# A change to a kernel

A Trainium2 kernel in raw Bass. Each change is traced through the code before it is run; then its result is given, and at the end why.

## The inputs

From the reference program:

~~~python
kernel_name = 'mk_dlrm_tower_d1_rec_r8_bd5c98'
~~~

The reference program's inputs, by name, type and shape:

~~~text
dense_ctx: float32 [2048, 16]
ids: int32 [2048, 26]
tbl_0: float32 [125000, 32]
tbl_1: float32 [1250, 32]
tbl_2: float32 [125000, 32]
tbl_3: float32 [12500, 32]
tbl_4: float32 [1250, 32]
tbl_5: float32 [125000, 32]
tbl_6: float32 [12500, 32]
tbl_7: float32 [12500, 32]
tbl_8: float32 [12500, 32]
tbl_9: float32 [1000, 32]
tbl_10: float32 [12500, 32]
tbl_11: float32 [1250, 32]
tbl_12: float32 [1000, 32]
tbl_13: float32 [12500, 32]
tbl_14: float32 [1250, 32]
tbl_15: float32 [125000, 32]
tbl_16: float32 [1000, 32]
tbl_17: float32 [1000, 32]
tbl_18: float32 [1250, 32]
tbl_19: float32 [1250, 32]
tbl_20: float32 [125000, 32]
tbl_21: float32 [1250, 32]
tbl_22: float32 [1250, 32]
tbl_23: float32 [1000, 32]
tbl_24: float32 [125000, 32]
tbl_25: float32 [1250, 32]
W_top1: float32 [272, 512]
b_top1: float32 [512]
W_top2: float32 [512, 256]
b_top2: float32 [256]
W_top3: float32 [256, 1]
L0_rec_W1: float32 [128, 26, 26]
L0_rec_b1: float32 [128]
L0_rec_W2: float32 [128, 128, 26]
L0_rec_b2: float32 [128]
~~~

## The kernel

This version passes the check below. Parts that the changes do not touch are left out, as marked.

~~~python
import concourse.bass as bass
from concourse import mybir
from contextlib import ExitStack
F32 = mybir.dt.float32
ALU = mybir.AluOpType
ACT = mybir.ActivationFunctionType
F16 = mybir.dt.float16
BF16 = mybir.dt.bfloat16
P = 128
TOKENS, FIELDS, EMB, DENSE = 2048, 26, 32, 16
H1, H2, TOP1, TOP2 = 128, 128, 512, 256
TILES = TOKENS // P
TILES_PER_BLOCK = 2
BLOCKS = TILES // TILES_PER_BLOCK
BLOCK = TILES_PER_BLOCK * P
G = P // EMB
STEPS = P // G
# ... lines 18 to 28 stand in the diff
LARGE = FIELDS - NSMALL
PER8, PER10 = 8, 10
SMALL_PARTS = ROWS8 // PER8
assert SMALL_PARTS * PER10 == ROWS10
SMALL_BLOCKS8, SMALL_BLOCKS10 = N8 * PER8, N10 * PER10
SMALL_CHUNKS = SMALL_BLOCKS8 + SMALL_BLOCKS10
SPLITS = 3
LAST_BLOCK = BLOCKS - 1
NA, NB_, NC = 8, 9, 9
# ... lines 38 to 42 left out
WITHIN = WITHIN_BC + NA * (NA + 1) // 2
CROSS = NA * NB_
MIXED = NA + NB_
FIRST = WITHIN + 1
SECOND = CROSS + MIXED
COLS = FIRST + SECOND
ONE = FIELDS
FIELDS1 = FIELDS + 1
# ... lines 51 to 56 stand in the diff
WID_B = FIELDS - B0
ROW_C = ROW_B + NB_ * WID_B
PAIRS = ROW_C + NC * NC
W = PAIRS + 1
GRAM_FIELDS = P // MIXED
# ... lines 62 to 65 left out
FOLDED = 3
UNFOLDED = NC - FOLDED
SHARES = UNFOLDED // FOLDED
FOLD = CROSS // SHARES
# ... lines 70 to 72 left out
DENSE_PAIRS = [(a, b) for a in range(SPLITS) for b in range(SPLITS) if a + b < 2 * SPLITS - 2]
STACK = len(DENSE_PAIRS)
W2_PARTS = (0, 4, 10, 18, FIELDS)
VEC_B1, VEC_B2, VEC_TOP1, VEC_TOP2, VEC_TOP3 = 0, 1, 2, 2 + TOP1 // P, 2 + (TOP1 + TOP2) // P
VECTORS = 2 + (TOP1 + 2 * TOP2) // P
def build(nc, dense, ids, tables, w_top1, w_top2, w1, w2, vectors, ids_small, rows_small, out):
    ctx = ExitStack()
    with ctx:
        def sb(name, shape, dt=F32):
            return ctx.enter_context(nc.sbuf_tensor(name, shape, dt))
        def sem(name):
            return ctx.enter_context(nc.semaphore(name))
        ids_all = sb("ids_all", [P, TILES, FIELDS], mybir.dt.int32)
        rows = [sb(f"rows{i}", [P, FIELDS * EMB]) for i in range(2)]
        raw = sb("raw", [P, STEPS, FIELDS])
        sums_flat = sb("sums", [P, FIELDS1 * W])
# ... lines 89 to 106 stand in the diff
        early = pairs[0].rearrange("p t c -> p (t c)")
        small_rows = early[:, 0:SMALL_CHUNKS * EMB]
        dense_rows = early[:, SMALL_CHUNKS * EMB:SMALL_CHUNKS * EMB + TILES * DENSE].rearrange(
# ... lines 110 to 112 left out
        at = TOKENS // 2
        top1_dense = early[0:DENSE, at:at + TOP1]
        at += TOP1
        top_parts = early[0:DENSE, at:at + SPLITS * TOP1 // 2].bitcast(BF16).rearrange("p (s n) -> p s n", n=TOP1)
        weights1 = sb("weights1", [P, FIELDS1, P])
        gram = sb("gram", [P, BLOCK])
        weights2 = sb("weights2", [P, SLOTS, P])
# ... lines 120 to 133 stand in the diff
        wide1 = late[:, 0:FIELDS1 * FIRST].rearrange("p (j c) -> p j c", c=FIRST)
        wide2 = sb("wide2", [P, SLOTS, ROWS2])
        w1_rows = wide2[:, :, :].rearrange("p c r -> p (c r)")[:, 0:FIELDS * FIELDS]
        w2_t = weights1[:, 0:FIELDS, :]
        dense_t = sb("dense_t", [P, TOKENS], BF16)
        dense_w = sb("dense_w", [P, TOP1], BF16)
        identity_b = sb("identity_b", [P, P], BF16)
        y_now = late[0:1, 8 * BLOCK:9 * BLOCK]
# ... lines 142 to 152 stand in the diff
        diag_cleared = sem("diag_cleared")
        diag_ones = sem("diag_ones")
# ... lines 155 to 160 stand in the diff
        consts_ready = sem("consts_ready")
        pair_w_ready = sem("pair_w_ready")
        pair_w_raw = sem("pair_w_raw")
# ... lines 164 to 166 left out
        wide_ready = sem("wide_ready")
        wide_own = sem("wide_own")
# ... lines 169 to 177 left out
        triples_done = sem("triples_done")
        triples_copied = sem("triples_copied")
# ... lines 180 to 182 left out
        small_split = sem("small_split")
        ids_int_loaded = sem("ids_int_loaded")
        ids_half_ready = sem("ids_half_ready")
        onehot_ready = sem("onehot_ready")
        look_done = sem("look_done")
        look_added = sem("look_added")
        gram_ready = sem("gram_ready")
        folded = sem("folded")
        z_done = sem("z_done")
        z_copied = sem("z_copied")
        mlp_done = sem("mlp_done")
        mlp_copied = sem("mlp_copied")
        y_stored = sem("y_stored")
        dense_jobs = [range(t, t + 4) for t in range(0, TILES, 4)]
        wide1_jobs = [range(j, min(j + 4, FIELDS1)) for j in range(0, FIELDS1, 4)]
        wide2_jobs = [range(j, min(j + 4, SLOTS)) for j in range(0, SLOTS, 4)]
        SUMS_FROM = 0
        DENSE_FROM = SUMS_FROM + FIELDS
# ... lines 201 to 218 stand in the diff
        PIECES = 4
        TENS_BY = (4, 6, 8, 9, 10)
        assert NA // 2 + PIECES == PER8 and TENS_BY[-1] == PER10
        HALF_STEPS = G + 1 + NB_ + NA + PIECES
        def pair_column(l0, d):
            return OFF_A[d] if l0 == A0 else OFF_BC[d] + (NC - d) * (l0 == C0)
        def pair_run(c0, num, row, wid, n, d):
            return sums[:, c0:c0 + num, row + d:row + d + (wid + 1) * (n - d - 1) + 1:wid + 1]
        def through(i, q, each, more=0):
            return i * (TILES_PER_BLOCK * each) + (q * each + more)
        def columns(q):
            q %= TILES_PER_BLOCK
            return slice(P * q, P * (q + 1))
        def columns_first(q):
            q %= TILES_PER_BLOCK
            return slice(BLOCK + P * q, BLOCK + P * (q + 1))
        def wait_for(eng, semaphore, value):
            if not isinstance(value, int) or value > 0:
                eng.wait_ge(semaphore, value)
        block = ctx.enter_context(nc.Block())
        @block.sync
        def _(sp):
            def load_ids(k):
                sp.dma_start(ids_int[:, :], ids_small[k:k + 1, :].broadcast_to([P, NSMALL * P])
                             ).then_inc(ids_int_loaded, 16)
            def load_w2(n):
                lo, hi = W2_PARTS[n:n + 2]
# ... lines 246 to 252 stand in the diff
            sp.dma_start(small_rows, rows_small).then_inc(small_rows_loaded, 16)
            for n in range(1, len(W2_PARTS) - 1):
                load_w2(n)
# ... lines 256 to 262 stand in the diff
            sp.wait_ge(top_split, 2 * SPLITS - 1)
            for n, (_a, b) in enumerate(DENSE_PAIRS):
                sp.dma_start(dense_w[DENSE * n:DENSE * (n + 1), :], top_parts[:, b, :]).then_inc(dense_w_loaded, 16)
            sp.wait_ge(ids_half_ready, 3)
            load_ids(3)
            def store_y(t):
                sp.wait_ge(mlp_copied, (t + 1) * RESULTS)
                sp.dma_start(out.rearrange("n o -> o n")[:, P * t:P * (t + 1)],
# ... lines 271 to 277 stand in the diff
                                     trip2[FOLD * x:FOLD * (x + 1), UNFOLDED + n, cols]).then_inc(folded, 16)
                for c in range(GRAM_FIELDS):
                    sp.dma_start(gram[MIXED * c:MIXED * (c + 1), cols],
                                 trip2[CROSS:SECOND, c, cols]).then_inc(gram_ready, 16)
# ... lines 282 to 287 stand in the diff
                if t > 0:
                    store_y(t - 1)
            store_y(TILES - 1)
            sp.wait_ge(y_stored, 16 * TILES)
# ... lines 292 to 310 left out
        def _(dve):
            def set_ones(n):
                for h in (n, n + 1):
                    nc.vector.memset(pairs[h][:, :, WITHIN:FIRST], 1.0).then_inc(ones_ready, 1)
                    nc.vector.memset(pairs[h][:, :, COLS:PADDED], 0.0).then_inc(ones_ready, 1)
# ... lines 316 to 321 stand in the diff
            nc.vector.tensor_copy(identity_b[:, :], identity[:, :]).then_inc(identity_b_ready, 1)
            dve.wait_ge(w1_loaded, 16)
            lm = w1_rows.rearrange("p (l m) -> p l m", m=FIELDS)
# ... lines 325 to 330 left out
            dve.wait_ge(vecs_loaded, 16)
            nc.vector.tensor_copy(pair_w[:, PAIRS:W], vecs[:, VEC_B1:VEC_B1 + 1]).then_inc(pair_w_ready, 1)
            dve.wait_ge(pair_w_raw, 3)
            for l0, n, wid, at in ((A0, NA, FIELDS, 0), (B0, NB_, WID_B, ROW_B), (C0, NC, NC, ROW_C)):
                first = l0 * (FIELDS + 1)
# ... lines 336 to 341 left out
            def step(ins):
                steps[0] += 1
                ins.then_inc(wide_step, 1)
# ... lines 345 to 347 left out
            def add_wide1(groups):
                for second in (False, True):
                    for l0, n, row, wid, others in groups:
                        for c0, num, base, per_l, lo, by in others:
                            for d in range(n - second):
                                e = d + second
                                at = pair_column(l0, e)
                                first = (l0 * W + per_l * e if second else (l0 + e) * W) + base
# ... lines 356 to 379 left out
            def make_wide2():
# ... lines 381 to 410 left out
                nc.vector.tensor_scalar(bias[:, :], vecs[:, VEC_B2:VEC_B2 + 1], float(EMB), None, ALU.mult).then_inc(wide_ready, 1)
# ... lines 412 to 421 left out
            def split_dense():
                dve.wait_ge(dense_loaded, 16)
                at = 0
                for a in range(SPLITS):
                    num = sum(pair[0] == a for pair in DENSE_PAIRS)
# ... lines 427 to 435 left out
            def split_top():
                dve.wait_ge(small_loaded, 16 * SMALL_LOADS)
# ... lines 438 to 444 left out
            def await_ids(i, q, more):
                dve.wait_ge(ids_half_ready, through(i, q, 1, more + 1))
            def find_eight(i, q, more, buf, a, onehots=later_onehots):
                if a == 0 and onehots is later_onehots:
                    wait_for(dve, look_done, through(i, q, 2, 2 * more - 1))
                nc.vector.tensor_scalar(
                    onehots[0][:, a].rearrange("p f n -> p (f n)"), ids_half[buf][:, 0:N8 * P],
                    row_of[0:SMALL_PARTS, a:a + 1], None, ALU.is_equal).then_inc(onehot_ready, 1)
            def find_ten(i, q, more, buf, a, onehots=later_onehots):
                if a == 0 and onehots is later_onehots:
                    wait_for(dve, look_done, through(i, q, 2, 2 * more))
                nc.vector.tensor_scalar(
                    onehots[1][:, a].rearrange("p f n -> p (f n)"), ids_half[buf][:, N8 * P:NSMALL * P],
                    row_of[0:SMALL_PARTS, PER8 + a:PER8 + a + 1], None, ALU.is_equal).then_inc(onehot_ready, 1)
            def find_rows(i, q, more, buf, onehots=later_onehots):
                await_ids(i, q, more)
                for a in range(PER8):
# ... lines 462 to 475 stand in the diff
                nc.vector.transpose(raw[:, :, :].rearrange("p t f -> p f t"),
                                    rows[q % 2][:, :].rearrange("p (f t) -> p f t", t=EMB)
# ... lines 478 to 493 stand in the diff
                    nc.vector.tensor_copy(dst[:, :, FIRST + CROSS:COLS], x[:, :, A0:C0]).then_inc(half_ready, 1)
                    for d in range(NB_):
# ... lines 496 to 509 left out
                    for n in range(PIECES):
                        at = slice(HALF // PIECES * n, HALF // PIECES * (n + 1))
# ... lines 512 to 516 left out
                        if find and h == 0:
                            find_eight(i, q, 2, q % 2, NA // 2 + n)
# ... lines 519 to 526 stand in the diff
            split_small()
            find_rows(0, 1, 0, 1, second_onehots)
# ... lines 529 to 535 stand in the diff
            dve.wait_ge(diag_ones, 2 * G)
            product_tile(0, 0, look=False, find=False)
            make_wide1((C0,))
# ... lines 539 to 545 stand in the diff
            product_tile(LAST_BLOCK, 0, find=False)
            product_tile(LAST_BLOCK, 1, look=False, find=False)
        @block.tensor
        def _(pe):
            pe.wait_ge(identity_ready, 1)
            def take_bank(n):
                if n >= len(ring):
                    pe.wait_ge(ring_emptied, n - len(ring) + 1)
                return ring[n % len(ring)]
            def look_up(i, q, more, group):
                num, per, first = ((N8, PER8, 0), (N10, PER10, SMALL_BLOCKS8))[group]
                pe.wait_ge(onehot_ready, through(i, q, ONEHOTS, more * ONEHOTS + (PER8 if group == 0 else ONEHOTS)))
                wait_for(pe, look_added, through(i, q, 2, 2 * more + group))
                for f in range(num):
# ... lines 560 to 566 stand in the diff
            def look_up_early(k, group):
                num, per, first = ((N8, PER8, 0), (N10, PER10, SMALL_BLOCKS8))[group]
                pe.wait_ge(small_split, 2 * SPLITS - 1)
                pe.wait_ge(onehot_ready, k * ONEHOTS + (PER8 if group == 0 else ONEHOTS))
                for f in range(num):
# ... lines 572 to 578 stand in the diff
                ins.then_inc(look_done, 1)
            pe.wait_ge(pair_w_ready, 4)
# ... lines 581 to 589 left out
            def first_weights_by_feature():
                pe.wait_ge(wide_ready, 1)
                pe.wait_ge(wide_own, OWN_COPIES)
                for n, job in enumerate(wide1_jobs):
                    bank = take_bank(WIDE1_FROM + n)
                    for x, j in enumerate(job):
                        ins = nc.tensor.transpose(bank[0:FIRST, P * x:P * (x + 1)], wide1[:, j, :], identity[:, :])
                    ins.then_inc(ring_filled, 1)
            def second_weights_by_feature():
                pe.wait_ge(wide_ready, 2)
                pe.wait_ge(ring_emptied, WIDE2_FROM)
                for n, job in enumerate(wide2_jobs):
                    bank = take_bank(WIDE2_FROM + n)
                    for x, j in enumerate(job):
                        ins = nc.tensor.transpose(bank[0:ROWS2, P * x:P * (x + 1)], wide2[:, j, :], identity[:, :])
                    ins.then_inc(ring_filled, 1)
                pe.wait_ge(small_loaded, 16 * SMALL_LOADS)
            def dense_by_feature():
                pe.wait_ge(dense_split, 2 * SPLITS - 1)
                pe.wait_ge(identity_b_ready, 1)
                for n, job in enumerate(dense_jobs):
                    pe.wait_ge(ring_emptied, DENSE_FROM + max(n - 1, 0))
                    for x, t in enumerate(job):
                        ins = nc.tensor.matmul(acc_mlp[n % 2][:, P * x:P * (x + 1)],
# ... lines 614 to 638 stand in the diff
                ins.then_inc(triples_done, 1)
# ... lines 640 to 646 stand in the diff
                                     start=(j == 0), stop=False)
            def sum_cross(i, q):
                cols = columns(q)
                pe.wait_ge(folded, through(i, q + 1, 16 * FOLDED * SHARES))
                for c in range(UNFOLDED):
                    ins = nc.tensor.matmul(acc_z[:, cols], weights2[0:FULL, c, :], trip2[0:FULL, c, cols],
                                           start=False, stop=(c == UNFOLDED - 1))
                ins.then_inc(z_done, 1)
            def sum_cross_unfolded():
                cols = columns(-1)
                for c in range(NC):
                    ins = nc.tensor.matmul(acc_z[:, cols], weights2[0:CROSS, c, :], trip2[0:CROSS, c, cols],
                                           start=False, stop=(c == NC - 1))
                ins.then_inc(z_done, 1)
            def sum_pairs(i, q):
                cols = columns(q)
                pe.wait_ge(gram_ready, through(i, q + 1, 16 * NC))
                pe.wait_ge(z_copied, through(i, q, 2, 1))
                nc.tensor.matmul(acc_z[:, columns_first(q)], weights1[0:FIRST, ONE, :], trip1[0:FIRST, ONE, cols],
                                 start=True, stop=False)
                nc.tensor.matmul(acc_z[:, columns_first(q)], weights2[0:GRAM, SLOT_GRAM, :], gram[0:GRAM, cols],
                                 start=False, stop=False)
                nc.tensor.matmul(acc_z[:, columns_first(q)], weights2[0:ALL2, ONE1, :], trip2[0:ALL2, NC, cols],
                                 start=False, stop=True).then_inc(z_done, 1)
            def mlp_result(i, q, r):
                cols = columns(q)
                def copied(n):
                    return through(i, q, RESULTS, n)
                acc = acc_mlp[r % 2]
                if r < RES1:
                    if r == 0:
                        pe.wait_ge(z_copied, through(i, q, 2, 2))
                    wait_for(pe, mlp_copied, copied(max(r - 1, 0)))
                    chunk = slice(P * r, P * (r + 1))
                    nc.tensor.matmul(acc[:, cols], top1[:, 0, chunk], z[:, 0, cols], start=True, stop=False)
                    nc.tensor.matmul(acc[:, cols], top1[:, 1, chunk], z[:, 1, cols], start=False, stop=False)
                    ins = nc.tensor.matmul(acc[:, cols], dense_w[:, chunk],
                                           dense_t[:, bass.ds(through(i, q, P), P)], start=False, stop=True)
                elif r < RES1 + RES2:
                    pe.wait_ge(mlp_copied, copied(RES1))
                    m = r - RES1
                    for k in range(RES1):
                        ins = nc.tensor.matmul(acc[:, cols], top2[:, k, P * m:P * (m + 1)], hid1[:, k, cols],
                                               start=(k == 0), stop=(k == RES1 - 1))
# ... lines 691 to 743 stand in the diff
                for q in range(TILES_PER_BLOCK):
                    tile(i, q)
            for q in range(TILES_PER_BLOCK):
# ... lines 747 to 752 left out
        def _(act):
# ... lines 754 to 756 left out
            def convert_ids(i, q, more):
                buf = (q + more) % 2
                act.wait_ge(ids_int_loaded, through(i, q, 16, 16 * more + 16))
                wait_for(act, onehot_ready, through(i, q, ONEHOTS, ONEHOTS * (more - 1)))
                nc.scalar.copy(ids_half[buf][:, :], ids_int[0:SMALL_PARTS, :]).then_inc(ids_half_ready, 1)
            act.wait_ge(consts_ready, 2)
            for h in range(2):
                nc.scalar.copy(diag[h].rearrange("p t j g -> p (t j g)"),
                               zero_one[:, 0:1].broadcast_to([P, HALF * FIELDS1 * G])).then_inc(diag_cleared, 1)
            act.wait_ge(diag_cleared, 2)
            for h in range(2):
                for g in range(G):
                    lanes = slice(EMB * g, EMB * (g + 1))
                    nc.scalar.copy(diag[h][lanes, :, ONE, g],
                                   zero_one[lanes, 1:2].broadcast_to([EMB, HALF])).then_inc(diag_ones, 1)
# ... lines 772 to 775 left out
            for j in range(FIELDS):
# ... lines 777 to 779 left out
                nc.scalar.copy(sums[:, j, :], bank[:, 0:W]).then_inc(ring_emptied, 1)
# ... lines 781 to 786 left out
            def second_weights_by_feature():
# ... lines 788 to 792 left out
                act.wait_ge(small_loaded, 16 * SMALL_LOADS)
            def dense_by_feature():
                for n in range(len(dense_jobs)):
                    act.wait_ge(ring_filled, DENSE_FROM + n + 1)
                    nc.scalar.copy(dense_t[:, 4 * P * n:4 * P * (n + 1)], acc_mlp[n % 2][:, :]).then_inc(ring_emptied, 1)
# ... lines 798 to 800 left out
            def own_weights(d):
                for l0, n, row, wid in ((A0, NA, 0, FIELDS), (B0, NB_, ROW_B, WID_B), (C0, NC, ROW_C, NC)):
                    if d < n:
                        at = pair_column(l0, d)
# ... lines 805 to 824 stand in the diff
                act.wait_ge(z_done, through(i, q, 2, 1))
                nc.scalar.activation(z[:, 1, cols], acc_z[:, cols], ACT.Identity,
                                     bias=bias[:, 0:1]).then_inc(z_copied, 1)
            def copy_first_sum(i, q):
                cols = columns(q)
                act.wait_ge(z_done, through(i, q, 2, 2))
                nc.scalar.copy(z[:, 0, cols], acc_z[:, columns_first(q)]).then_inc(z_copied, 1)
            def copy_result(i, q, r):
                cols = columns(q)
                act.wait_ge(mlp_done, through(i, q, RESULTS, r + 1))
                if r < RES1:
                    ins = nc.scalar.activation(hid1[:, r, cols], acc_mlp[r % 2][:, cols], ACT.Relu,
                                               bias=bias_top1[:, r:r + 1])
                elif r < RES1 + RES2:
                    m = r - RES1
                    ins = nc.scalar.activation(hid2[:, m, cols], acc_mlp[r % 2][:, cols], ACT.Relu,
                                               bias=bias_top2[:, m:m + 1])
                else:
                    wait_for(act, y_stored, through(i, q, 16))
# ... lines 844 to 860 stand in the diff
            await_sums()
# ... lines 862 to 869 stand in the diff
            copy_second_sum(0, 0)
# ... lines 871 to 882 stand in the diff
            for q in range(TILES_PER_BLOCK):
                tile(LAST_BLOCK, q, look=False)
            copy_second_sum(BLOCKS, -1)
# ... lines 886 to 925 left out
~~~

## The check

Each version is built for the chip and then run in the instruction-level simulator with its race detector on. The run must end, and the outputs must be finite and agree with the reference within bounds. A version can fail by a data race, a semaphore race, a deadlock, NaN or inf, wrong values, a read of memory that it has not written, or a refusal by the build. The simulator fills memory that was never written with NaN and refuses most reads of bytes that still belong to an earlier tile.

## Change 1, to the kernel above

~~~diff
--- before.py
+++ after.py
@@ -18,11 +18,14 @@
 HALF = STEPS // 2
 HALVES = 2 * TILES_PER_BLOCK
 BANK_STEPS = 4
-BANKS_PER_HALF = HALF // BANK_STEPS
-BANKS_PER_TILE = 2 * BANKS_PER_HALF
-BANKS_PER_BLOCK = TILES_PER_BLOCK * BANKS_PER_TILE
+ROUND_STEPS = 2 * BANK_STEPS
+ROUNDS_PER_HALF = HALF // ROUND_STEPS
+ROUNDS_PER_TILE = 2 * ROUNDS_PER_HALF
+DONE = 3
+DONE_PER_TILE = DONE * ROUNDS_PER_TILE
+DONE_PER_BLOCK = TILES_PER_BLOCK * DONE_PER_TILE
 ROWS8, ROWS10 = 1000, 1250
-TABLES8, TABLES10 = (9, 12, 16, 17, 23), (25,)
+TABLES8, TABLES10 = (9, 12, 16, 17, 23), (22, 25)
 ORDER = tuple(f for f in range(FIELDS) if f not in TABLES8 + TABLES10) + TABLES8 + TABLES10
 N8, N10 = len(TABLES8), len(TABLES10)
 NSMALL = N8 + N10
@@ -51,6 +54,7 @@
 KEPT = NC + 1
 STRIP = P // 2
 SECOND_STRIP = STRIP // 2 + 1
+LAST_STRIP = STRIP // 2 + 1
 PADDED = FIRST + STRIP + SECOND_STRIP
 assert FIRST > STRIP and COLS <= PADDED
 ROW_B = NA * FIELDS
@@ -89,18 +93,20 @@
         sums = sums_flat[:, :].rearrange("p (j c) -> p j c", c=W)
         pairs = [sb(f"pairs{i}", [P, HALF, PADDED])[:, :, :] for i in range(2)]
         diag = [sb(f"diag{i}", [P, HALF, FIELDS1, G])[:, :, :, :] for i in range(2)]
-        def onehots_in(flat, at):
-            eight = flat[0:SMALL_PARTS, at:at + SMALL_BLOCKS8 * P // 2].bitcast(BF16).rearrange(
+        WORDS8, WORDS10 = SMALL_BLOCKS8 * P // 2, SMALL_BLOCKS10 * P // 2
+        def onehots_in(flat8, at8, flat10, at10):
+            eight = flat8[0:SMALL_PARTS, at8:at8 + WORDS8].bitcast(BF16).rearrange(
                 "p (a f n) -> p a f n", a=PER8, n=P)
-            at += SMALL_BLOCKS8 * P // 2
-            ten = flat[0:SMALL_PARTS, at:at + SMALL_BLOCKS10 * P // 2].bitcast(BF16).rearrange(
+            ten = flat10[0:SMALL_PARTS, at10:at10 + WORDS10].bitcast(BF16).rearrange(
                 "p (a f n) -> p a f n", a=PER10, n=P)
             return eight, ten
         trip1 = sb("trip1", [P, FIELDS1, BLOCK])
         trip2 = sb("trip2", [P, KEPT, BLOCK])
-        first_onehots = onehots_in(trip1[:, :, :].rearrange("p j n -> p (j n)"), 0)
-        second_onehots = onehots_in(pairs[1].rearrange("p t c -> p (t c)"), 0)
-        later_onehots = onehots_in(sums_flat, 0)
+        late = sb("late", [P, max(FIELDS1 * FIRST, 9 * BLOCK)])
+        flat = trip1[:, :, :].rearrange("p j n -> p (j n)")
+        first_onehots = onehots_in(flat, 0, flat, WORDS8)
+        second_onehots = onehots_in(pairs[1].rearrange("p t c -> p (t c)"), 0, late, 0)
+        later_onehots = onehots_in(sums_flat, 0, sums_flat, WORDS8)
         small_parts = sb("small_parts", [SMALL_PARTS, SMALL_CHUNKS, SPLITS, EMB], BF16)
         ids_int = sb("ids_int", [P, NSMALL * P], mybir.dt.int32)
         ids_half = [sb(f"ids_half{i}", [SMALL_PARTS, NSMALL * P], F16) for i in range(2)]
@@ -120,14 +126,14 @@
         pair_w = sb("pair_w", [P, W])
         identity = sb("identity", [P, P])
         top1 = sb("top1", [P, 2, TOP1])
-        top2 = sb("top2", [P, TOP1 // P, TOP2])
-        vecs = sb("vecs", [P, VECTORS])
+        at = WORDS8 + WORDS10
+        top2 = sums_flat[:, at:at + TOP1 // P * TOP2].rearrange("p (m n) -> p m n", n=TOP2)
+        vecs = sb("vecs", [P, VECTORS + LAST_STRIP])
         bias = sb("bias", [P, 1])
         bias_top1 = vecs[:, VEC_TOP1:VEC_TOP1 + TOP1 // P]
         bias_top2 = vecs[:, VEC_TOP2:VEC_TOP2 + TOP2 // P]
         top3 = vecs[:, VEC_TOP3:VEC_TOP3 + TOP2 // P]
         zero_one = sb("zero_one", [P, 2])
-        late = sb("late", [P, max(FIELDS1 * FIRST, 9 * BLOCK)])
         z = late[:, 0:2 * BLOCK].rearrange("p (m n) -> p m n", n=BLOCK)
         hid1 = late[:, 2 * BLOCK:6 * BLOCK].rearrange("p (m n) -> p m n", n=BLOCK)
         hid2 = late[:, 6 * BLOCK:8 * BLOCK].rearrange("p (m n) -> p m n", n=BLOCK)
@@ -142,11 +148,11 @@
         row_int = sb("row_int", [P, PER8 + PER10], mybir.dt.int32)
         row_of = sb("row_of", [P, PER8 + PER10])
         acc_first = [ctx.enter_context(nc.psum_tensor(f"acc_first{i}", [P, 512], F32)) for i in range(2)]
-        acc_second = [ctx.enter_context(nc.psum_tensor(f"acc_second{i}", [P, 512], F32)) for i in range(2)]
+        acc_second = ctx.enter_context(nc.psum_tensor("acc_second", [P, 512], F32))
         acc_z = ctx.enter_context(nc.psum_tensor("acc_z", [P, 512], F32))
-        acc_look = ctx.enter_context(nc.psum_tensor("acc_look", [P, 512], F32))
+        acc_look = [ctx.enter_context(nc.psum_tensor(f"acc_look{i}", [P, 512], F32)) for i in range(2)]
         acc_mlp = [ctx.enter_context(nc.psum_tensor(f"acc_mlp{i}", [P, 512], F32)) for i in range(2)]
-        ring = [acc_z, acc_look] + acc_mlp
+        ring = [acc_z, acc_look[0]] + acc_mlp
         ids_loaded = sem("ids_loaded")
         w1_loaded = sem("w1_loaded")
         vecs_loaded = sem("vecs_loaded")
@@ -155,6 +161,7 @@
         w2_loaded = [sem(f"w2_loaded{i}") for i in range(len(W2_PARTS) - 1)]
         dense_loaded = sem("dense_loaded")
         small_loaded = sem("small_loaded")
+        top2_loaded = sem("top2_loaded")
         identity_ready = sem("identity_ready")
         identity_ones = sem("identity_ones")
         identity_b_ready = sem("identity_b_ready")
@@ -201,18 +208,16 @@
         WIDE1_FROM = DENSE_FROM + len(dense_jobs)
         WIDE2_FROM = WIDE1_FROM + len(wide1_jobs)
         JOBS = WIDE2_FROM + len(wide2_jobs)
-        SUMS_AFTER = 1
         FIRST_RESULTS = 4
-        EARLY_AFTER = {1: 4, 3: 5, 5: 6}
-        MIDDLE_AFTER, MIDDLE_RESULTS = 4, (0, 1)
-        LAST_RESULTS = (2, 3)
-        SUMS_BY = ((0, 9, 4), (9, 18, 5), (18, FIELDS, 6))
-        EARLY_LOOK8, EARLY_LOOK10 = 6, 2
-        IDS_AFTER = 3
+        EARLY_AFTER = {0: 4, 1: 5, 2: 6}
+        RESULTS_AT_ONCE = 2
+        SUMS_BY = ((0, 6, 2), (6, 11, 3), (11, 16, 4), (16, 21, 5), (21, FIELDS, 6))
+        EARLY_LOOK8 = 1
+        IDS_AFTER = 2
         ONEHOTS = PER8 + PER10
         RES1, RES2 = TOP1 // P, TOP2 // P
         RESULTS = RES1 + RES2 + 1
-        SMALL_LOADS = 3
+        SMALL_LOADS = 2
         LOOK_EARLY = (14, 17)
         IDS_FIRST = 8
         OWN_COPIES = 2 * (NA + NB_ + NC)
@@ -246,7 +251,7 @@
                 sp.dma_start(w2_t[:, lo:hi, :], w2[:, lo:hi, :]).then_inc(w2_loaded[n], 16)
             sp.dma_start(ids_all[:, :, :], ids).then_inc(ids_loaded, 16)
             sp.dma_start(w1_rows, w1.rearrange("i l m -> i (l m)")).then_inc(w1_loaded, 16)
-            sp.dma_start(vecs[:, :], vectors).then_inc(vecs_loaded, 16)
+            sp.dma_start(vecs[:, 0:VECTORS], vectors).then_inc(vecs_loaded, 16)
             sp.dma_start(dense_rows, dense).then_inc(dense_loaded, 16)
             load_ids(0)
             load_w2(0)
@@ -256,7 +261,6 @@
             sp.dma_start(top1_dense, w_top1[H1 + H2:H1 + H2 + DENSE, :]).then_inc(small_loaded, 16)
             sp.dma_start(top1[:, :, :], w_top1[0:H1 + H2, :].rearrange("(m p) n -> p m n", p=P)).then_inc(
                 small_loaded, 16)
-            sp.dma_start(top2[:, :, :], w_top2.rearrange("(m p) n -> p m n", p=P)).then_inc(small_loaded, 16)
             for k in (1, 2):
                 sp.wait_ge(ids_half_ready, k)
                 load_ids(k)
@@ -271,7 +275,7 @@
                              y_now[:, columns(t)]).then_inc(y_stored, 16)
             for t in range(TILES):
                 cols = columns(t)
-                sp.wait_ge(triples_copied, 2 * BANKS_PER_TILE * (t + 1))
+                sp.wait_ge(triples_copied, DONE_PER_TILE * (t + 1))
                 for n in range(FOLDED if t < TILES - 1 else 0):
                     for x in range(SHARES):
                         sp.dma_start(trip2[SECOND:FULL, SHARES * n + x, cols],
@@ -282,6 +286,10 @@
                 for c in range(NC - GRAM_FIELDS):
                     sp.dma_start(trip2[SECOND + MIXED * c:SECOND + MIXED * (c + 1), NC, cols],
                                  trip2[CROSS:SECOND, GRAM_FIELDS + c, cols]).then_inc(gram_ready, 16)
+                if t == 0:
+                    sp.wait_ge(wide_ready, 2)
+                    sp.wait_ge(wide_own, OWN_COPIES)
+                    sp.dma_start(top2, w_top2.rearrange("(m p) n -> p m n", p=P)).then_inc(top2_loaded, 16)
                 if t + 4 <= TILES:
                     sp.wait_ge(ids_half_ready, t + 4)
                     load_ids(t + 4)
@@ -316,6 +324,7 @@
                 dve.wait_ge(ones_ready, 2 * (n + 2))
             for n in range(2):
                 nc.vector.memset(zero_one[:, n:n + 1], float(n)).then_inc(consts_ready, 1)
+            nc.vector.memset(vecs[:, VECTORS:VECTORS + LAST_STRIP], 0.0).then_inc(consts_ready, 1)
             dve.wait_ge(row_int_ready, 2)
             nc.vector.tensor_copy(row_of[:, :], row_int[:, :]).then_inc(row_of_ready, 1)
             dve.wait_ge(identity_ready, 1)
@@ -462,14 +471,14 @@
                     find_eight(i, q, more, buf, a, onehots)
                 for a in range(PER10):
                     find_ten(i, q, more, buf, a, onehots)
-            def add_parts(i, q, more, buf, group, acc=acc_look):
+            def add_parts(i, q, more, buf, group, acc=None):
                 f, num = ((LARGE, N8), (LARGE + N8, N10))[group]
                 dve.wait_ge(look_done, through(i, q, 2, 2 * more + group + 1))
                 nc.vector.tensor_reduce(
                     rows[buf][:, EMB * f:EMB * (f + num)].rearrange("p (f k) -> p f k", k=EMB),
-                    acc[:, 0:num * SPLITS * EMB].rearrange("p (f s k) -> p f k s", s=SPLITS, k=EMB),
+                    (acc_look[group] if acc is None else acc)[:, 0:num * SPLITS * EMB].rearrange("p (f s k) -> p f k s", s=SPLITS, k=EMB),
                     mybir.AxisListType.X, ALU.add).then_inc(look_added, 1)
-            def product_tile(i, q, look=True, find=True, late_look=False):
+            def product_tile(i, q, look=True, find=True):
                 dve.wait_ge(gathered[q], i * (16 * LARGE) + 16 * LARGE)
                 dve.wait_ge(look_added, through(i, q, 2, 2))
                 wait_for(dve, half_ready, i * (HALVES * HALF_STEPS) + 2 * q * HALF_STEPS)
@@ -478,16 +487,15 @@
                                     ).then_inc(raw_ready, 1)
                 dve.wait_ge(raw_ready, i * TILES_PER_BLOCK + (q + 1))
                 dve.sem_inc(rows_free, 1)
-                if look and not late_look:
-                    add_parts(i, q, 1, (q + 1) % 2, 0)
                 for h in range(2):
                     if look and h == 1:
-                        add_parts(i, q, 1, (q + 1) % 2, int(not late_look))
+                        for group in range(2):
+                            add_parts(i, q, 1, (q + 1) % 2, group)
                     x = raw[:, HALF * h:HALF * (h + 1), :]
                     bc = x[:, :, B0:FIELDS].rearrange("p t (s l) -> p t s l", s=2)
                     half = 2 * q + h
                     dst = pairs[half % 2]
-                    wait_for(dve, triples_done, i * (2 * BANKS_PER_BLOCK) + 2 * BANKS_PER_HALF * (half - 1))
+                    wait_for(dve, triples_done, i * DONE_PER_BLOCK + DONE * ROUNDS_PER_HALF * (half - 1))
                     for g in range(G):
                         lanes = slice(EMB * g, EMB * (g + 1))
                         nc.vector.tensor_copy(diag[half % 2][lanes, :, 0:FIELDS, g], x[lanes]).then_inc(half_ready, 1)
@@ -519,8 +527,6 @@
                         if find and h == 1:
                             for a in range(TENS_BY[n], TENS_BY[n + 1]):
                                 find_ten(i, q, 2, q % 2, a)
-                if look and late_look:
-                    add_parts(i, q, 1, (q + 1) % 2, 1)
             split_dense()
             dve.wait_ge(row_of_ready, 1)
             find_rows(0, 0, 0, 0, first_onehots)
@@ -529,7 +535,7 @@
             split_top()
             for k in range(2):
                 for group in range(2):
-                    add_parts(0, k, 0, k, group, (acc_first, acc_second)[group][k])
+                    add_parts(0, k, 0, k, group, (acc_first[k], (acc_second, acc_look[1])[k])[group])
             set_ones(0)
             make_wide1((A0, B0))
             dve.wait_ge(diag_cleared, 2)
@@ -539,7 +545,7 @@
             make_wide2()
             dve.wait_ge(wide_own, OWN_COPIES)
             find_rows(0, 2, 0, 0)
-            product_tile(0, 1, late_look=True)
+            product_tile(0, 1)
             with dve.Fori(1, LAST_BLOCK) as i:
                 for q in range(TILES_PER_BLOCK):
                     product_tile(i, q)
@@ -560,7 +566,7 @@
                     at = SPLITS * EMB * f
                     for a in range(per):
                         ins = nc.tensor.matmul(
-                            acc_look[:, at:at + SPLITS * EMB], later_onehots[group][:, a, f, :],
+                            acc_look[group][:, at:at + SPLITS * EMB], later_onehots[group][:, a, f, :],
                             small_parts[:, first + per * f + a].rearrange("p s k -> p (s k)"),
                             start=(a == 0), stop=(a == per - 1))
                 ins.then_inc(look_done, 1)
@@ -572,7 +578,7 @@
                     at = SPLITS * EMB * f
                     for a in range(per):
                         ins = nc.tensor.matmul(
-                            (acc_first, acc_second)[group][k][:, at:at + SPLITS * EMB],
+                            (acc_first[k], (acc_second, acc_look[1])[k])[group][:, at:at + SPLITS * EMB],
                             (first_onehots, second_onehots)[k][group][:, a, f, :],
                             small_parts[:, first + per * f + a].rearrange("p s k -> p (s k)"),
                             start=(a == 0), stop=(a == per - 1))
@@ -614,25 +620,26 @@
                                                dense_parts[:, t, :, :].rearrange("p s d -> p (s d)"),
                                                identity_b[:, :], start=True, stop=True)
                     ins.then_inc(ring_filled, 1)
-            def triple_banks(i, n):
-                half, s = divmod(n, BANKS_PER_HALF)
+            def triple_round(i, m):
+                half, s = divmod(m, ROUNDS_PER_HALF)
                 if s == 0:
                     pe.wait_ge(half_ready, i * (HALVES * HALF_STEPS) + HALF_STEPS * (half + 1))
-                wait_for(pe, triples_copied, i * (2 * BANKS_PER_BLOCK) + 2 * (n - 1) - 1)
-                for x in range(BANK_STEPS):
-                    t = BANK_STEPS * s + x
-                    for lo, hi in ((0, STRIP), (STRIP, FIRST)):
-                        ins = nc.tensor.matmul(
-                            acc_first[n % 2][lo:hi, FIELDS1 * G * x:FIELDS1 * G * (x + 1)],
-                            pairs[half % 2][:, t, lo:hi],
-                            diag[half % 2][:, t, :, :].rearrange("p j g -> p (j g)"), start=True, stop=True)
-                ins.then_inc(triples_done, 1)
-                wait_for(pe, triples_copied, i * (2 * BANKS_PER_BLOCK) + 2 * (n - 1))
-                for x in range(BANK_STEPS):
-                    t = BANK_STEPS * s + x
+                for b in range(2):
+                    wait_for(pe, triples_copied, i * DONE_PER_BLOCK + (DONE * (m - 1) + b + 1))
+                    for x in range(BANK_STEPS):
+                        t = ROUND_STEPS * s + BANK_STEPS * b + x
+                        for lo, hi in ((0, STRIP), (STRIP, FIRST)):
+                            ins = nc.tensor.matmul(
+                                acc_first[b][lo:hi, FIELDS1 * G * x:FIELDS1 * G * (x + 1)],
+                                pairs[half % 2][:, t, lo:hi],
+                                diag[half % 2][:, t, :, :].rearrange("p j g -> p (j g)"), start=True, stop=True)
+                    ins.then_inc(triples_done, 1)
+                wait_for(pe, triples_copied, i * DONE_PER_BLOCK + DONE * m)
+                for x in range(ROUND_STEPS):
+                    t = ROUND_STEPS * s + x
                     for lo, hi in ((0, STRIP), (STRIP, PADDED - FIRST)):
                         ins = nc.tensor.matmul(
-                            acc_second[n % 2][lo:hi, KEPT * G * x:KEPT * G * (x + 1)],
+                            acc_second[lo:hi, KEPT * G * x:KEPT * G * (x + 1)],
                             pairs[half % 2][:, t, FIRST + lo:FIRST + hi],
                             diag[half % 2][:, t, FIELDS1 - KEPT:FIELDS1, :].rearrange("p j g -> p (j g)"),
                             start=True, stop=True)
@@ -640,7 +647,7 @@
             def sum_triples(i, q, lo, hi):
                 cols = columns(q)
                 if lo == 0:
-                    pe.wait_ge(triples_copied, through(i, q + 1, 2 * BANKS_PER_TILE))
+                    pe.wait_ge(triples_copied, through(i, q + 1, DONE_PER_TILE))
                     wait_for(pe, z_copied, through(i, q, 2))
                 for j in range(lo, hi):
                     nc.tensor.matmul(acc_z[:, cols], weights1[0:FIRST, j, :], trip1[0:FIRST, j, cols],
@@ -691,53 +698,52 @@
                 else:
                     pe.wait_ge(mlp_copied, copied(RES1 + RES2))
                     for k in range(RES2):
-                        ins = nc.tensor.matmul(acc[0:1, cols], top3[:, k:k + 1], hid2[:, k, cols],
+                        ins = nc.tensor.matmul(acc[0:LAST_STRIP, cols],
+                                               vecs[:, VEC_TOP3 + k:VEC_TOP3 + k + LAST_STRIP], hid2[:, k, cols],
                                                start=(k == 0), stop=(k == RES2 - 1))
                 ins.then_inc(mlp_done, 1)
             def tile(i, q, look=True):
-                for n in range(BANKS_PER_TILE):
-                    triple_banks(i, BANKS_PER_TILE * q + n)
-                    if n == SUMS_AFTER:
-                        sum_cross(i, q - 1)
-                        if look:
-                            look_up(i, q, 2, 0)
-                        sum_pairs(i, q - 1)
-                    if n == MIDDLE_AFTER:
-                        for r in MIDDLE_RESULTS:
-                            mlp_result(i, q - 1, r)
-                for r in LAST_RESULTS:
-                    mlp_result(i, q - 1, r)
+                for m in range(ROUNDS_PER_TILE):
+                    triple_round(i, ROUNDS_PER_TILE * q + m)
+                if look:
+                    look_up(i, q, 2, 0)
+                sum_cross(i, q - 1)
+                sum_pairs(i, q - 1)
                 if look:
                     look_up(i, q, 2, 1)
+                for r in range(RESULTS_AT_ONCE):
+                    mlp_result(i, q - 1, r)
                 for lo, hi, r in SUMS_BY:
                     sum_triples(i, q, lo, hi)
                     mlp_result(i, q - 1, r)
             def first_tile():
-                for n in range(BANKS_PER_TILE):
-                    triple_banks(0, n)
+                for m in range(ROUNDS_PER_TILE):
+                    triple_round(0, m)
                 first_weights_by_feature()
                 pe.wait_ge(ring_emptied, WIDE2_FROM)
                 sum_triples(0, 0, 0, FIELDS)
                 second_weights_by_feature()
                 pe.wait_ge(ring_emptied, JOBS)
                 look_up(0, 2, 0, 0)
+                look_up(0, 2, 0, 1)
                 sum_cross(0, 0)
                 sum_pairs(0, 0)
                 pe.wait_ge(dense_w_loaded, 16 * STACK)
                 for r in range(FIRST_RESULTS):
                     mlp_result(0, 0, r)
             def second_tile():
-                for n in range(BANKS_PER_TILE):
-                    triple_banks(0, BANKS_PER_TILE + n)
-                    if n == EARLY_LOOK10:
-                        look_up(0, 2, 0, 1)
-                    if n in EARLY_AFTER:
-                        mlp_result(0, 0, EARLY_AFTER[n])
-                    if n == EARLY_LOOK8:
+                for m in range(ROUNDS_PER_TILE):
+                    triple_round(0, ROUNDS_PER_TILE + m)
+                    if m == EARLY_LOOK8:
                         look_up(0, 3, 0, 0)
+                    if m == min(EARLY_AFTER):
+                        pe.wait_ge(top2_loaded, 16)
+                    if m in EARLY_AFTER:
+                        mlp_result(0, 0, EARLY_AFTER[m])
                 sum_triples(0, 1, 0, FIELDS)
                 look_up(0, 3, 0, 1)
             dense_by_feature()
+            pe.wait_ge(consts_ready, 3)
             first_tile()
             second_tile()
             with pe.Fori(1, LAST_BLOCK) as i:
@@ -805,20 +811,23 @@
                         for c0, num in ((l0, n), (ONE, 1)):
                             nc.scalar.copy(wide1[:, c0:c0 + num, at:at + n - d],
                                            pair_run(c0, num, row, wid, n, d)).then_inc(wide_own, 1)
-            def copy_triples(i, n):
-                q, first = divmod(n, BANKS_PER_TILE)
+            def copy_triples(i, m):
+                q, first = divmod(m, ROUNDS_PER_TILE)
                 if first == 0:
                     wait_for(act, z_done, through(i, q, 2, -2))
-                act.wait_ge(triples_done, i * (2 * BANKS_PER_BLOCK) + (2 * n + 1))
-                tokens = slice(BANK_STEPS * G * n, BANK_STEPS * G * (n + 1))
+                from_token = ROUND_STEPS * G * m
+                for b in range(2):
+                    act.wait_ge(triples_done, i * DONE_PER_BLOCK + (DONE * m + b + 1))
+                    at = from_token + BANK_STEPS * G * b
+                    nc.scalar.copy(
+                        trip1[0:FIRST, :, at:at + BANK_STEPS * G].rearrange("p j (t g) -> p t j g", g=G),
+                        acc_first[b][0:FIRST, 0:BANK_STEPS * FIELDS1 * G].rearrange(
+                            "p (t j g) -> p t j g", j=FIELDS1, g=G)).then_inc(triples_copied, 1)
+                act.wait_ge(triples_done, i * DONE_PER_BLOCK + DONE * (m + 1))
                 nc.scalar.copy(
-                    trip1[0:FIRST, :, tokens].rearrange("p j (t g) -> p t j g", g=G),
-                    acc_first[n % 2][0:FIRST, 0:BANK_STEPS * FIELDS1 * G].rearrange(
-                        "p (t j g) -> p t j g", j=FIELDS1, g=G)).then_inc(triples_copied, 1)
-                act.wait_ge(triples_done, i * (2 * BANKS_PER_BLOCK) + (2 * n + 2))
-                nc.scalar.copy(
-                    trip2[0:SECOND, :, tokens].rearrange("p j (t g) -> p t j g", g=G),
-                    acc_second[n % 2][0:SECOND, 0:BANK_STEPS * KEPT * G].rearrange(
+                    trip2[0:SECOND, :, from_token:from_token + ROUND_STEPS * G].rearrange(
+                        "p j (t g) -> p t j g", g=G),
+                    acc_second[0:SECOND, 0:ROUND_STEPS * KEPT * G].rearrange(
                         "p (t j g) -> p t j g", j=KEPT, g=G)).then_inc(triples_copied, 1)
             def copy_second_sum(i, q):
                 cols = columns(q)
@@ -844,17 +853,13 @@
                     ins = nc.scalar.copy(y_now[:, cols], acc_mlp[r % 2][0:1, cols])
                 ins.then_inc(mlp_copied, 1)
             def tile(i, q, look=True):
-                for n in range(BANKS_PER_TILE):
-                    if look and n == IDS_AFTER:
+                for m in range(ROUNDS_PER_TILE):
+                    if look and m == IDS_AFTER:
                         convert_ids(i, q, 3)
-                    copy_triples(i, BANKS_PER_TILE * q + n)
-                    if n == SUMS_AFTER:
-                        copy_second_sum(i, q - 1)
-                        copy_first_sum(i, q - 1)
-                    if n == MIDDLE_AFTER:
-                        for r in MIDDLE_RESULTS:
-                            copy_result(i, q - 1, r)
-                for r in range(len(MIDDLE_RESULTS), RESULTS):
+                    copy_triples(i, ROUNDS_PER_TILE * q + m)
+                copy_second_sum(i, q - 1)
+                copy_first_sum(i, q - 1)
+                for r in range(RESULTS):
                     copy_result(i, q - 1, r)
             dense_by_feature()
             convert_ids(0, 2, 0)
@@ -862,8 +867,8 @@
             for d in range(NB_):
                 own_weights(d)
             act.wait_ge(dense_w_loaded, 16 * STACK)
-            for n in range(BANKS_PER_TILE):
-                copy_triples(0, n)
+            for m in range(ROUNDS_PER_TILE):
+                copy_triples(0, m)
             convert_ids(0, 3, 0)
             first_weights_by_feature()
             second_weights_by_feature()
@@ -871,12 +876,12 @@
             copy_first_sum(0, 0)
             for r in range(FIRST_RESULTS):
                 copy_result(0, 0, r)
-            for n in range(BANKS_PER_TILE):
-                if n == IDS_AFTER:
+            for m in range(ROUNDS_PER_TILE):
+                if m == IDS_AFTER:
                     convert_ids(0, 4, 0)
-                copy_triples(0, BANKS_PER_TILE + n)
-                if n in EARLY_AFTER:
-                    copy_result(0, 0, EARLY_AFTER[n])
+                copy_triples(0, ROUNDS_PER_TILE + m)
+                if m in EARLY_AFTER:
+                    copy_result(0, 0, EARLY_AFTER[m])
             with act.Fori(1, LAST_BLOCK) as i:
                 for q in range(TILES_PER_BLOCK):
                     tile(i, q)
~~~

### Trace

1. Hunks in order.
- Constants: `ROUND_STEPS`=8, `ROUNDS_PER_HALF`=2, `ROUNDS_PER_TILE`=4, `DONE`=3, 12 per tile, 24 per block. `TABLES10` gains 22: N10=2, NSMALL=7, LARGE=19, 60 chunks. `LAST_STRIP`=33.
- Buffers: the second one-hot tens move to `late`; `top2` moves into `sums_flat`; `vecs` widens.
- PSUM: one `acc_second`, two `acc_look`; `ring` holds `acc_look[0]`.
- SP: `top2` load moves to t=0 under `top2_loaded`; `SMALL_LOADS`=2.
- DVE: zero memset of the `vecs` tail; both `add_parts` at h==1.
- PE: rounds, new tile order, 33-row last matmul, wait `consts_ready` 3.
- ACT: three copies per round, `IDS_AFTER`=2.

2. Space and shapes. Bytes per partition: `top2` -4096, `vecs` +132, `small_parts` +1920, `ids_int` +512, two `ids_half` +512, net -1020. PSUM is 2+1+1+2+2 = 8 banks, all that exist. `acc_second` uses 10·4·8=320 columns, `acc_first` 27·4·4=432, look-ups 480 and 192: all within 512. One-hot words are 2560+1280=3840; `pairs[1]` takes only the 2560 (it has 3584), `late` takes 1280. `early` holds 1920+256=2176 words. W=208+162+81+1=452, so `sums_flat` has 12204 words and `top2` sits at 3840..4864, disjoint from `later_onehots`.

3. Round counts. Does PE overwrite a bank before ACT copied it? Round m, bank b waits for `DONE * (m - 1) + b + 1`: m=0 none; m=1 gives 1, 2, then 3 for `acc_second`; i=1, m=0 gives 22, 23, 24; m=7 gives i·24+19, 20, 21. ACT increments in the order bank 0, bank 1, second, so each value names the right copy. ACT waits for 3m+1, 3m+2, 3m+3, matching PE's increments. Tokens 32m, 32m+16, and 32 together for `trip2`; m=7 ends at 256. Matched.

4. `pairs` reuse. DVE waits for `DONE * ROUNDS_PER_HALF * (half - 1)`: half 2 gives 6, the end of half 0; half 3 gives 12; block 1 half 0 gives 24-6=18, the end of half 2. The buffer overwritten was last used by exactly that half. SP and `sum_triples` use 12 per tile.

5. Early look-ups. PE and DVE both select acc_first[0], acc_second for k=0 and acc_first[1], acc_look[1] for k=1. Could the first triples overwrite `acc_second` before DVE reads it? They wait for `half_ready`, raised by DVE after its in-order `add_parts`. `acc_look[1]` is outside the ring and its next writer waits for `look_added` 5.

6. Tens in `late`. Does ACT's `own_weights`, writing `wide1` over late words 0..3429, race with PE reading the tens? `convert_ids(0,2,0)` only requires one-hots 18, which is not enough. However, ACT has earlier passed `dense_by_feature`, waiting for `ring_filled` of `DENSE_FROM`+1 and above. PE raises those in `dense_by_feature`, called after the left-out lines 581 to 589; the early look-ups must lie there, since DVE needs `look_done` 4 and no later printed PE call makes them, and LOOK_EARLY is (14, 17), below 26. The Trainium skill's TensorE page states that matmuls complete in program order, so the reads are over. DVE's `make_wide1` follows `add_parts`, which waits for `look_done` 4. The line that fills the ones column is left out.

7. `top2` in the sums. Readers of the sums are ACT's `own_weights` (`wide_own`) and DVE's wide builders (`wide_ready` 1, 2). SP waits for both completely before the DMA. The first `top2` read is r=4, in `second_tile` at m=0 after `pe.wait_ge(top2_loaded, 16)`. DVE reaches `make_wide2` after product tile 0, which needs nothing SP does later, so SP does not block it. `load_ids(4)` follows; ACT needs it only at tile 1, m=2.

8. Look-up ordering, the deadlock question. In `first_tile`, `look_up(0, 2, 0, 1)` waits for `look_added` 5, which DVE gives in `product_tile(0, 1)` at h==1. On the way DVE needs `triples_done` 6 (PE has made 12), ids 4 (ACT converts tile 3 before the weights; `load_ids(3)` precedes SP's loop), and `look_done` 5 for `find_eight` (just raised). It then adds group 0, giving 5; PE looks up the tens, giving `look_done` 6; DVE adds group 1. No cycle.

9. Middle tile T. PE after four rounds looks up eights of T+2, waiting for `look_added` 2T+4, given in product tile T at h==1. The tens wait for 2T+5, which DVE gives in product tile T+1 at h==1. Does anything before that need PE's tens or later work? Its h==0 needs triples of tile T, complete; `look_done` 2T+5, complete; ids T+4, converted by ACT at m==2 of tile T from SP's iteration T-1. The tens' one-hots need `look_done` 2T+6, and the printed `find_ten` calls stand under h==1, after both adds; the first four are in left-out lines. PE stalls there but is released. Last: T=13 waits for 31, given by product tile 14, whose `look` stays True.

10. Second tile. Eights of tile 3 at m=1 wait for one-hots 62 and `look_added` 6. DVE makes the eights in h==0 and both adds at the start of h==1, before PE's m=2 needs half 3. Tens wait for 7, given in loop tile 2. ACT's `EARLY_AFTER` order agrees with PE's: results 4, 5, 6 after rounds 0, 1, 2. The keys span three of four rounds.

11. PE and ACT in the loop. ACT copies four rounds, then second and first sums, then seven results; PE produces in that order. The z sum waits for `z_copied` 2T before starting in `acc_z`, and no other start lies between `sum_triples` and its `sum_cross`, so the bits survive. SUMS_BY covers 0..26 with r=2..6. mlp r=0 waits for all seven earlier copies. SP's `store_y(t-1)` follows the DMAs that PE's sums of tile t need.

12. Last matmul. Columns VEC_TOP3=8: k=0 reads 8..40, k=1 reads 9..41, of 43. Columns 8, 9 are loaded; 10 up are zeroed by the third `consts_ready` increment, and PE waits for 3. ACT's wait of 2 is met by DVE's ordered increments, zero_one first. ACT reads row 0 only, whose weight column is still the real one.

13. SMALL_LOADS=2 equals the two remaining `small_loaded` DMAs. The gather, input packing and final drain are left out; their use of N10 and LARGE is not shown.

14. No failing path emerges. The riskiest new access is the second one-hot tens in `late`, beneath ACT's writes of `wide1`; it is closed by `act.wait_ge(ring_filled, DENSE_FROM + n + 1)` together with PE's matmul order. The long wait of the tens look-up ends as traced. The forecast is a pass, with residual doubt in unseen lines.

Verdict before the run: it passes the check (chance of passing: 81 in 100).

### Result

The version failed with a semaphore race.

~~~text
SemaphoreRace: PE (I-3072) waits for semaphore $145 folded >= 192, which can be met by SP (I-101) (incremented it to 112), SP (I-102) (incremented it to 128), SP (I-103) (incremented it to 144), SP (I-104) (incremented it to 160), SP (I-105) (incremented it to 176), SP (I-106) (incremented it to 192) and also by SP (I-102) (incremented it to 128), SP (I-103) (incremented it to 144), SP (I-104) (incremented it to 160), SP (I-105) (incremented it to 176), SP (I-106) (incremented it to 192), SP (I-121) (incremented it to 208): on hardware the wait may pass after either.
~~~

## Trying a fix

Each tile but the last posts `FOLDED * SHARES` = 6 folding DMAs, so 96 on `folded`. PE's wait for 192 is `sum_cross(1, -1)`, for tile 1. I-101 to I-106 are tile 1's folds (112 to 192); I-121 is tile 2's first. The message's second set omits I-101 and counts I-121 instead.

The new `tile` runs all four rounds of tile 2 before `sum_cross`. ACT can therefore bring `triples_copied` to 36 and SP can issue tile 2's folds while tile 1's are in flight and PE has not waited. Formerly `SUMS_AFTER` placed that wait after the second bank of eight.

A repair must order each tile's increments after the previous tile's. SP can wait for its own earlier DMAs, keeping the new PE order. `gram_ready` has the same slip in `sum_pairs`.

~~~diff
--- before.py
+++ after.py
@@ -277,4 +277,6 @@
                 cols = columns(t)
                 sp.wait_ge(triples_copied, DONE_PER_TILE * (t + 1))
+                wait_for(sp, folded, 16 * FOLDED * SHARES * t)
+                wait_for(sp, gram_ready, 16 * NC * t)
                 for n in range(FOLDED if t < TILES - 1 else 0):
                     for x in range(SHARES):
~~~

At tile t SP waits for 96t on `folded` and 144t on `gram_ready`, the full totals of its earlier DMAs, so a later increment follows all those that PE's wait counts. Those DMAs are already issued and need no other engine, so no cycle arises; t=15 posts no folds, and 1440 is the total by then. No space changes. The remaining doubt is a second fault hidden behind this early stop, in the moved buffers or left-out lines. Chance of passing: 85 in 100.

The patched version passed the check.

The run confirms that the patched version passes the check; it was not run on a chip. The patch cures the fault: SP posts a tile's folding and `gram_ready` DMAs only once the previous tile's have landed. It gives up the overlap between those DMAs of neighbouring tiles and keeps the new PE order. The try's "A repair must order each tile's increments after the previous tile's" is too strict: increments that follow PE's wait for the previous tile would be safe too. No run tested the two waits apart, so the need for the `gram_ready` wait rests on the code, where `sum_pairs` shows the same pattern.

## Why change 1 failed

The Trainium skill's DMA page gives the rule: DMAs may complete out of order, and a semaphore shared by DMAs in flight can fill from a later one. An increment that a wait does not count must follow that wait or the increments it counts. Earlier, PE's wait preceded banks that SP needed before the next DMAs. After change 1 it does not, so on a chip PE could read stale `trip2` rows.

The trace in hindsight. Step 11 missed the fault. It said "SP's `store_y(t-1)` follows the DMAs that PE's sums of tile t need". That gives only SP's issue order and does not ask whether the next tile's DMAs could be counted in PE's wait. Steps 9 and 11 traced the new order of `tile` for deadlock and for accumulation. Neither visited `folded` or `gram_ready`, and step 4 closed SP's side with only "SP and `sum_triples` use 12 per tile".

The printed code was enough. `pe.wait_ge(folded, through(i, q + 1, 16 * FOLDED * SHARES))` now comes after four `triple_round` calls, and SP's next folds need no PE work beyond those rounds. Tile 0 is still safe, because `first_tile` sums it before `second_tile` starts any round.

Step 14's "No failing path emerges" is false for the same reason.

To carry over. When a wait on a DMA semaphore shared by successive tiles is moved later, check whether the next tile's DMAs can now be issued before it passes. If they can, and nothing makes them follow the awaited tile's DMAs, their increments can stand in for an unfinished DMA of that tile.
